# A change to a kernel

A Trainium2 kernel in Tile. Each change is traced through the code before it is run; then its result is given, and at the end why.

## The kernel

This version passes the check below. Parts that the changes do not touch are left out, as marked.

~~~python
from contextlib import ExitStack
import concourse.bass as bass
import concourse.tile as tile
from concourse import mybir
from concourse.masks import make_identity
from concourse._compat import with_exitstack
F32 = mybir.dt.float32
I32 = mybir.dt.int32
AF = mybir.ActivationFunctionType
OP = mybir.AluOpType
AX = mybir.AxisListType
PSUM = bass.MemoryType.PSUM
DRAM = bass.MemoryType.DRAM
P = 128
RADIAL = 50
# ... lines 16 to 48 left out
):
    nc = tc.nc
    N, F = x.shape
    E = src.shape[0]
    NB = (N + P - 1) // P
    NFULL = N // P
    NREM = N - NFULL * P
    CE = 8
    GE = P * CE
    NGF = E // GE
    TAIL = E - NGF * GE
    TP, TCE = 112, 6
    assert F == P and TAIL == TP * TCE and 0 < NREM < P
    NG = NGF + 1
    GROUPS = [(g * GE, P, CE) for g in range(NGF)] + [(NGF * GE, TP, TCE)]
    RW = 2 * F + 1
    ROWS = 50 * P
    assert ROWS >= N + P
    KR = 64
    STEP = CUTOFF / (RADIAL - 1)
    COEFF = -0.5 / STEP ** 2
    dram = ctx.enter_context(tc.tile_pool(name="dram", bufs=1, space=DRAM))
    p_src = dram.tile([NB * P, F], F32, name="p_src")
    p_dst = dram.tile([NB * P, F], F32, name="p_dst")
    t_dst = [dram.tile([ROWS, RW], F32, name=f"t_dst{i}") for i in range(2)]
    t_src = [dram.tile([ROWS, F], F32, name=f"t_src{i}") for i in range(2)]
    row_id = dram.tile([2, E], F32, name="row_id")
    row_lo = dram.tile([2, E], F32, name="row_lo")
    const = ctx.enter_context(tc.tile_pool(name="const", bufs=1))
# ... lines 78 to 91 left out
    before = const.tile([P, P], F32, name="before")
    nc.vector.tensor_scalar(before, cols, part, None, op0=OP.is_lt)
    eps = const.tile([P, 1], F32, name="eps")
# ... lines 95 to 128 left out
    attw = const.tile([P, 3, F], F32, name="attw")
    nc.scalar.dma_start(attw, att_w.rearrange("o (s f) -> o s f", s=3).to_broadcast([P, 3, F]))
    attb = const.tile([P, 1], F32, name="attb")
# ... lines 132 to 139 left out
    with tc.tile_pool(name="init", bufs=1) as init, \
            tc.tile_pool(name="initw", bufs=3) as initw, \
            tc.tile_pool(name="initp", bufs=2, space=PSUM) as initp:
# ... lines 143 to 146 left out
        x_sb = init.tile([P, NB, F], F32, name="x_sb")
# ... lines 148 to 150 left out
        RP = 80
        raw = init.tile([RP, 2, E // RP], I32, name="raw")
# ... lines 153 to 174 left out
        for b0 in range(0, NB, 4):
# ... lines 176 to 183 left out
            pj_sb = initw.tile([P, 4, 2, F], F32, name="pj_sb")
# ... lines 185 to 188 left out
    with tc.tile_pool(name="eload", bufs=2) as eload, \
            tc.tile_pool(name="egat", bufs=3) as egat, \
            tc.tile_pool(name="ework", bufs=2) as ework, \
            tc.tile_pool(name="eout", bufs=6) as eout, \
            tc.tile_pool(name="ep1", bufs=2, space=PSUM) as ep1, \
            tc.tile_pool(name="ep2", bufs=2, space=PSUM) as ep2, \
            tc.tile_pool(name="ep3", bufs=3, space=PSUM) as ep3:
# ... lines 196 to 225 left out
            to = ework.tile([P, 2, CE], F32, name="to")
# ... lines 227 to 235 left out
        def messages(g):
# ... lines 237 to 241 left out
            nc.vector.tensor_reduce(ew3[:n, g, :C], prod[:n, :C], AX.X, OP.add)
            nc.vector.tensor_add(ga[:n, :C], ga[:n, :C], gb[:n, :C])
            h1 = ework.tile([F, CE, P], F32, name="h1")
            for c0 in range(0, C, 4):
# ... lines 246 to 252 left out
                nc.scalar.activation(h1[:, c0:c0 + cc, :n], pa[:, :cc, :n], AF.Silu, bias=bm1c)
# ... lines 254 to 260 left out
            for c in range(C):
# ... lines 262 to 271 left out
                for s, tabs, part_ in ((1, t_dst, sums[:n, :RW]), (0, t_src, sums[:n, RW:])):
                    t = tabs[c % 2]
                    nc.gpsimd.indirect_dma_start(
                        out=t[:, :],
                        out_offset=bass.IndirectOffsetOnAxis(ap=rows[:n, s, c:c + 1], axis=0),
                        in_=part_, in_offset=None, compute_op=OP.add)
# ... lines 278 to 282 left out
    node = ctx.enter_context(tc.tile_pool(name="node", bufs=1))
    x1 = node.tile([P, NB, F], F32, name="x1")
    sup = node.tile([P, NB, F], F32, name="sup")
# ... lines 286 to 288 left out
    stat = ctx.enter_context(tc.tile_pool(name="stat", bufs=1))
    def layernorm(t, tag):
        for b in range(NB):
            st = stat.tile([P, 6], F32, name="st", bufs=4)
            nc.vector.bn_stats(st, t[:, b])
            nc.vector.bn_aggr(mv[:, b], st)
        rstd = stat.tile([P, NB], F32, name="rstd")
        nc.scalar.activation(rstd, mv[:, :, 1], AF.Sqrt, bias=eps)
        nc.vector.reciprocal(rstd, rstd)
        for b in range(NB):
            nc.vector.tensor_scalar(t[:, b], t[:, b], mv[:, b, 0:1], rstd[:, b:b + 1],
                                    op0=OP.subtract, op1=OP.mult)
    CB = 7
    assert NB % CB == 0
    with tc.tile_pool(name="nload", bufs=2) as nload, \
            tc.tile_pool(name="nwork", bufs=2) as nwork, \
            tc.tile_pool(name="np", bufs=1, space=PSUM) as npp:
        for b0 in range(0, NB, 4):
            nb = min(4, NB - b0)
            rs = slice(b0 * P, (b0 + nb) * P)
# ... lines 309 to 315 left out
            nc.vector.reciprocal(rc[:, :nb], rc[:, :nb])
            nc.vector.tensor_mul(sup[:, b0:b0 + nb], agg[:, :nb, F:2 * F],
                                 rc[:, :nb, None].to_broadcast([P, nb, F]))
# ... lines 319 to 336 left out
            nc.scalar.activation(u1[:, :nb], pu[:, :nb], AF.Silu, bias=bu1c)
# ... lines 338 to 340 left out
            nc.vector.tensor_scalar(u2[:, :nb], pv[:, :nb], bu2c, None, op0=OP.add)
# ... lines 342 to 344 left out
            nc.scalar.activation(u3[:, :nb], pw[:, :nb], AF.Silu, bias=bi1c)
            py = npp.tile([P, 4, F], F32, name="py")
# ... lines 347 to 350 left out
            nc.vector.tensor_copy(x1[:, b0:b0 + nb], py[:, :nb])
        layernorm(x1, "a")
        n2 = stat.tile([P, NB], F32, name="n2")
        for b0 in range(0, NB, CB):
            xb = x1[:, b0:b0 + CB]
            for other, to in ((xb, n2), (attw[:, 0:1].to_broadcast([P, CB, F]), a_t[:, 0]),
                              (attw[:, 1:2].to_broadcast([P, CB, F]), a_t[:, 1])):
                sq = nwork.tile([P, CB, F], F32, name="sq")
                nc.vector.tensor_mul(sq, xb, other)
                nc.vector.tensor_reduce(to[:, b0:b0 + CB], sq, AX.X, OP.add)
        pn = stat.tile([P, NB], F32, name="pn")
        nc.scalar.activation(pn, n2, AF.Sqrt)
        nc.vector.tensor_scalar(pn, pn, MIN_NORM, None, op0=OP.max)
        y = stat.tile([P, NB], F32, name="y")
        nc.vector.tensor_scalar(y, pn, CLIP, None, op0=OP.min)
        lp = stat.tile([P, NB], F32, name="lp")
        lm = stat.tile([P, NB], F32, name="lm")
        nc.scalar.activation(lp, y, AF.Ln, bias=1.0, scale=1.0)
        nc.scalar.activation(lm, y, AF.Ln, bias=1.0, scale=-1.0)
        nc.vector.tensor_sub(lp, lp, lm)
        nc.vector.tensor_scalar(lp, lp, 0.5, None, op0=OP.mult)
        y2 = stat.tile([P, NB], F32, name="y2")
        se = stat.tile([P, NB], F32, name="se")
        nc.vector.tensor_mul(y2, y, y)
        nc.vector.tensor_scalar(se, y2, 1.0 / 7, 1.0 / 5, op0=OP.mult, op1=OP.add)
        nc.vector.tensor_mul(se, se, y2)
        nc.vector.tensor_scalar(se, se, 1.0 / 3, None, op0=OP.add)
        nc.vector.tensor_mul(se, se, y2)
        nc.vector.tensor_scalar(se, se, 1.0, None, op0=OP.add)
        nc.vector.tensor_mul(se, se, y)
        near = stat.tile([P, NB], F32, name="near")
# ... lines 382 to 385 left out
        nc.vector.reciprocal(pn, pn)
        nc.vector.tensor_mul(s_log, lp, pn)
        nc.vector.tensor_mul(a_t, a_t, s_log[:, None, :].to_broadcast([P, 2, NB]))
    att_sum = node.tile([P, 2, NB], F32, name="att_sum")
    with tc.tile_pool(name="aload", bufs=2) as aload, \
            tc.tile_pool(name="awork", bufs=2) as awork, \
            tc.tile_pool(name="ap1", bufs=3, space=PSUM) as ap1, \
            tc.tile_pool(name="ap2", bufs=1, space=PSUM) as ap2:
        pS = ap2.tile([P, 2, NB], F32, name="pS")
        for g, (e0, n, C) in enumerate(GROUPS):
            ne = n * C
            los = aload.tile([P, 2, GE], F32, name="los")
            nc.sync.dma_start(los[:, :, :ne], row_lo[:, e0:e0 + ne].partition_broadcast(P))
            ohT = awork.tile([P, 2, CE, P], F32, name="ohT")
# ... lines 400 to 402 left out
            hot = awork.tile([P, CE, 3, NB], F32, name="hot")
            for s in range(2):
                nc.vector.tensor_tensor(
                    hot[:n, :C, 1 - s], cols[:n, None, :NB].to_broadcast([n, C, NB]),
                    hif[:n, s, g, :C, None].to_broadcast([n, C, NB]), op=OP.is_equal)
            lo = awork.tile([P, CE, P], F32, name="lo")
            nc.vector.tensor_tensor(
                lo[:n, :C], cols[:n, None, :].to_broadcast([n, C, P]),
                lof[:n, g, :C, None].to_broadcast([n, C, P]), op=OP.is_equal)
# ... lines 412 to 416 left out
            pick = awork.tile([P, CE, 2, NB], F32, name="pick")
            nc.vector.tensor_mul(pick[:n, :C], pg[:n, :C, :, :NB], hot[:n, :C, 0:2])
            lg = awork.tile([P, CE], F32, name="lg")
            nc.vector.tensor_reduce(lg[:n, :C], pick[:n, :C].rearrange("p c s b -> p c (s b)"),
                                    AX.X, OP.add)
            nc.vector.tensor_add(lg[:n, :C], lg[:n, :C], ew3[:n, g, :C])
            nc.scalar.activation(lg[:n, :C], lg[:n, :C], AF.Sigmoid, bias=attb[:n])
            nc.vector.tensor_mul(hot[:n, :C, 2], hot[:n, :C, 1],
                                 lg[:n, :C, None].to_broadcast([n, C, NB]))
            for c in range(C):
                nc.tensor.matmul(pS, lhsT=lo[:n, c], rhs=hot[:n, c, 1:3],
                                 start=(g == 0 and c == 0), stop=(g == NG - 1 and c == C - 1))
        nc.vector.tensor_copy(att_sum, pS)
    with tc.tile_pool(name="fload", bufs=3) as fload, tc.tile_pool(name="fwork", bufs=2) as fwork:
        rc = stat.tile([P, NB], F32, name="rc")
        nc.vector.tensor_scalar(rc, att_sum[:, 0], 1.0, None, op0=OP.max)
        nc.vector.reciprocal(rc, rc)
        f1 = stat.tile([P, NB], F32, name="f1")
        nc.vector.tensor_scalar(f1, att_sum[:, 1], 1.0, None, op0=OP.add)
        nc.vector.tensor_mul(f1, f1, s_log)
        n2 = stat.tile([P, NB], F32, name="n2b")
        for b0 in range(0, NB, CB):
            sl = slice(b0, b0 + CB)
            fa = fload.tile([P, CB, F], F32, name="fa")
            fb = fload.tile([P, CB, F], F32, name="fb")
            for t, a in zip(t_src, (fa, fb)):
                nc.sync.dma_start(a, t[b0 * P:(b0 + CB) * P].rearrange("(b p) f -> p b f", p=P))
            nc.vector.tensor_add(fa, fa, fb)
            nc.vector.tensor_mul(fa, fa, rc[:, sl, None].to_broadcast([P, CB, F]))
            nc.vector.tensor_add(sup[:, sl], sup[:, sl], fa)
            xs = fwork.tile([P, CB, F], F32, name="xs")
            nc.vector.tensor_mul(xs, x1[:, sl], f1[:, sl, None].to_broadcast([P, CB, F]))
            nc.vector.tensor_add(sup[:, sl], sup[:, sl], xs)
            sq = fwork.tile([P, CB, F], F32, name="sq2")
            nc.vector.tensor_mul(sq, sup[:, sl], sup[:, sl])
            nc.vector.tensor_reduce(n2[:, sl], sq, AX.X, OP.add)
        nrm = stat.tile([P, NB], F32, name="nrm")
        nc.scalar.activation(nrm, n2, AF.Sqrt)
        un = stat.tile([P, NB], F32, name="un")
        nc.vector.tensor_scalar(un, nrm, MIN_NORM, None, op0=OP.max)
        fac = stat.tile([P, NB], F32, name="fac")
        nc.scalar.activation(fac, un, AF.Tanh)
        nc.vector.reciprocal(un, un)
        nc.vector.tensor_mul(fac, fac, un)
        xn = stat.tile([P, NB], F32, name="xn")
        nc.vector.tensor_mul(xn, fac, nrm)
        nc.vector.tensor_scalar(xn, xn, MAXNORM, None, op0=OP.max)
        nc.vector.reciprocal(xn, xn)
        nc.vector.tensor_scalar(xn, xn, MAXNORM, None, op0=OP.mult)
        nc.vector.tensor_mul(fac, fac, xn)
        for b0 in range(0, NB, CB):
            sl = slice(b0, b0 + CB)
            nc.vector.tensor_mul(sup[:, sl], sup[:, sl], fac[:, sl, None].to_broadcast([P, CB, F]))
            nc.vector.tensor_add(x1[:, sl], x1[:, sl], sup[:, sl])
        layernorm(x1, "b")
        nc.sync.dma_start(out[:NFULL * P].rearrange("(b p) f -> p b f", p=P), x1[:, :NFULL])
        nc.sync.dma_start(out[NFULL * P:], x1[:NREM, NFULL])
W = 64
WE = 256
RK = 3
NT = 3
NOW = 1
N_NODE, N_ATT = 18, 73
@with_exitstack
def kernel_body(
    ctx: ExitStack,
    tc: tile.TileContext,
    x: bass.AP,
    src: bass.AP,
    dst: bass.AP,
    edge_attr: bass.AP,
    edge_weight: bass.AP,
    Wm1: bass.AP,
    bm1: bass.AP,
    Wm2: bass.AP,
    bm2: bass.AP,
# ... lines 493 to 502 left out
    att_w: bass.AP,
    att_b: bass.AP,
    out: bass.AP,
):
    nc = tc.nc
    with tc.tile_pool(name="verdict", bufs=1) as verdict:
        bad = verdict.tile([1, 1], I32, name="bad")
        window_path(tc, bad, x, src, dst, edge_attr, edge_weight, Wm1, bm1, Wm2, bm2, Wm3, bm3,
                    Wu1, bu1, Wu2, bu2, Wi1, bi1, Wi2, bi2, att_w, att_b, out)
        again = nc.values_load(bad[0:1, 0:1], min_val=0, max_val=1,
                               skip_runtime_bounds_check_because="it is the result of a comparison")
        with tc.If(again == 1):
            general_path(tc, x, src, dst, edge_attr, edge_weight, Wm1, bm1, Wm2, bm2, Wm3, bm3,
                         Wu1, bu1, Wu2, bu2, Wi1, bi1, Wi2, bi2, att_w, att_b, out)
@with_exitstack
def window_path(ctx, tc, bad, x, src, dst, edge_attr, edge_weight, Wm1, bm1, Wm2, bm2, Wm3, bm3,
                Wu1, bu1, Wu2, bu2, Wi1, bi1, Wi2, bi2, att_w, att_b, out):
    nc = tc.nc
    N, F = x.shape
    E = src.shape[0]
    NB = (N + P - 1) // P
    NFULL = N // P
    NREM = N - NFULL * P
    ROWS = 50 * P
    RROWS = ROWS + P
    KR = 64
    STEP = CUTOFF / (RADIAL - 1)
    COEFF = -0.5 / STEP ** 2
    GE = 4 * WE
    NG = (E + GE - 1) // GE
    NWIN = (E + WE - 1) // WE
    LAST = E - (NWIN - 1) * WE
    TAIL = E - (NG - 1) * GE
    assert F == P and 0 < NREM < P and LAST % 2 == 0 and LAST < WE and WE - LAST <= E
    assert N + GE - TAIL + (NG * 4 - NWIN) * 0 > 0 and N + WE - LAST <= ROWS and NG <= P
    LP = LAST // 2
    def windows(g):
        return min(4, NWIN - 4 * g)
    dram = ctx.enter_context(tc.tile_pool(name="dram", bufs=1, space=DRAM))
    p_src = dram.tile([ROWS, F], F32, name="p_src")
    p_dst = dram.tile([ROWS, F], F32, name="p_dst")
    t_src = [dram.tile([RK * RROWS, F], F32, name=f"t_src{i}") for i in range(NT)]
    x_t = dram.tile([F, NB, P], F32, name="x_t")
    row_lo = dram.tile([2, NG, GE], BF16, name="row_lo")
    const = ctx.enter_context(tc.tile_pool(name="const", bufs=1))
# ... lines 548 to 553 left out
    nc.vector.tensor_scalar(dump, part, float(RK * RROWS - P), None, op0=OP.add)
# ... lines 555 to 557 left out
    pads = const.tile([1, GE - TAIL], I32, name="pads")
    nc.gpsimd.iota(pads, pattern=[[1, GE - TAIL]], base=N, channel_multiplier=0)
    negs = const.tile([1, GE - TAIL], I32, name="negs")
    nc.vector.memset(negs, -1)
# ... lines 562 to 564 left out
    nc.vector.memset(ones, 1.0)
    ones_b = const.tile([P, P], BF16, name="ones_b")
    nc.vector.memset(ones_b, 1.0)
    before = const.tile([P, P], BF16, name="before")
    nc.vector.tensor_scalar(before, cols, part, None, op0=OP.is_lt)
    eps = const.tile([P, 1], F32, name="eps")
# ... lines 571 to 601 stand in the diff
    nc.vector.tensor_scalar(third, part.to_broadcast([P, P]), 3.0, None, op0=OP.is_lt)
    nc.vector.tensor_copy(ones3, third)
    def split3(pool, t, shape, tag):
        parts = []
        for i in range(3):
            b = pool.tile(shape, BF16, name=f"{tag}{i}")
# ... lines 608 to 610 left out
            parts.append(b)
# ... lines 612 to 615 left out
    wu2 = weight(Wu2, "wu2")
    wi1 = weight(Wi1, "wi1")
    wi2 = weight(Wi2, "wi2")
    bu1c = column(bu1, "bu1c")
    bu2c = column(bu2, "bu2c")
    bi1c = column(bi1, "bi1c")
# ... lines 622 to 630 stand in the diff
    row_f = keep.tile([P, 8, NG], F32, name="row_f")
    rel = keep.tile([P, 8, NG], F32, name="rel")
    hif = keep.tile([P, 2, 8, NG], F32, name="hif")
    lof = keep.tile([P, 8, NG], F32, name="lof")
    to_i = keep.tile([P, 8, NG], I32, name="to_i")
    rank_max = keep.tile([P, 8], F32, name="rank_max")
    ew3 = keep.tile([P, 8, NG], F32, name="ew3")
    nodeid = keep.tile([P, 4, NG], F32, name="nodeid")
    base_i = keep.tile([1, 4, NG], I32, name="base_i")
    badc = keep.tile([P, 1], F32, name="badc")
    acc = keep.tile([P, 3, ROWS], F32, name="acc")
# ... lines 642 to 653 stand in the diff
            nc.sync.dma_start(x_sb[:, :full],
# ... lines 655 to 660 stand in the diff
                for i in range(nb):
                    nc.tensor.transpose(pt[:, i], x_sb[:, b0 - lo + i], ident)
                xT = initw.tile([F, 4, P], F32, name="xT")
                nc.vector.tensor_copy(xT[:, :nb], pt[:, :nb])
                nc.scalar.dma_start(x_t[:, b0:b0 + nb], xT[:, :nb])
                pj = initp.tile([P, 4, 2, F], F32, name="pj")
                for i in range(nb):
                    nc.tensor.matmul(pj[:, i], lhsT=xT[:, i], rhs=wm1n, start=True, stop=True)
# ... lines 669 to 685 stand in the diff
        mx = init.tile([NG, 4], F32, name="mx")
        nc.vector.tensor_reduce(mx, dw, AX.X, OP.max)
        gone = init.tile([NG, 4, WE], F32, name="gone")
        nc.vector.tensor_scalar(gone, dw, 0.0, 1e6, op0=OP.is_lt, op1=OP.mult)
        nc.vector.tensor_add(gone, gone, dw)
        base = init.tile([NG, 4], F32, name="base")
        nc.vector.tensor_reduce(base, gone, AX.X, OP.min)
        nc.vector.tensor_sub(mx, mx, base)
        nc.vector.tensor_scalar(base, base, 0.0, float(ROWS - W), op0=OP.max, op1=OP.min)
        wide = init.tile([NG, 1], F32, name="wide")
        nc.vector.tensor_reduce(wide, mx, AX.X, OP.max)
        nc.vector.tensor_scalar(badc[:NG], wide, float(W), None, op0=OP.is_ge)
        pbase = initp.tile([P, 4, P], F32, name="pt")
        basex = init.tile([NG, 4, P], F32, name="basex")
        nc.vector.tensor_copy(basex, base[:, :, None].to_broadcast([NG, 4, P]))
# ... lines 701 to 704 left out
        nc.vector.tensor_scalar(nodeid, pbase[:, :, :NG], part, None, op0=OP.add)
        baseb = init.tile([P, 4, NG], F32, name="baseb")
        nc.vector.tensor_copy(baseb, pbase[:, :, :NG])
        dst_i = init.tile([P, 8, NG], I32, name="dst_i")
        for s, t in enumerate((src_i, dst_i)):
            for h in range(2):
# ... lines 711 to 718 left out
                if s:
                    nc.vector.tensor_sub(
                        rel[:, 4 * h:4 * h + 4].rearrange("p (k c) g -> p k c g", c=2),
                        pi[:, :, :NG].rearrange("p (k c) g -> p k c g", c=2),
                        baseb[:, 2 * h:2 * h + 2, None].to_broadcast([P, 2, 2, NG]))
        nc.vector.tensor_copy(src_f, src_i)
        ti = init.tile([P, 8, NG], I32, name="ti")
        for s, t in enumerate((src_i, dst_i)):
# ... lines 727 to 730 left out
        nc.vector.tensor_scalar(row_f, lof, float(ROWS // P), None, op0=OP.mult)
        nc.vector.tensor_add(row_f, row_f, hif[:, 0])
        nc.vector.tensor_single_scalar(raw, raw, P - 1, OP.bitwise_and)
        for s in range(2):
            rb = init.tile([NG, 4, 2, P], BF16, name="rb", bufs=2)
            nc.vector.tensor_copy(rb, raw[:, s].rearrange("g (k p c) -> g k c p", k=4, c=2))
            nc.scalar.dma_start(row_lo[s], rb.rearrange("g k c p -> g (k c p)"))
        b3 = split3(init, bm2x, [P, F], "bm2s")
        pick3 = init.tile([P, F], F32, name="pick3")
        sum3 = init.tile([P, F], F32, name="sum3")
        for i in range(3):
            is_i = init.tile([P, 1], F32, name=f"is{i}")
            nc.vector.tensor_scalar(is_i, part, float(i), None, op0=OP.is_equal)
            nc.vector.tensor_scalar(pick3 if i else sum3, b3[i], is_i, None, op0=OP.mult)
            if i:
# ... lines 746 to 757 stand in the diff
        t = t_src[0]
        if b >= 2 * NOW:
            n_scatter += 1
            t = t_src[n_scatter % NT]
        nc.gpsimd.indirect_dma_start(
            out=t[:, :], out_offset=bass.IndirectOffsetOnAxis(ap=to_i[:, b, g:g + 1], axis=0),
            in_=rows_, in_offset=None, compute_op=OP.add)
    with tc.tile_pool(name="eload", bufs=2) as eload, \
            tc.tile_pool(name="eattr", bufs=3) as eattr, \
            tc.tile_pool(name="egat", bufs=4) as egat, \
            tc.tile_pool(name="ework", bufs=2) as ework, \
            tc.tile_pool(name="ep1", bufs=2, space=PSUM) as ep1, \
            tc.tile_pool(name="ep2", bufs=2, space=PSUM) as ep2, \
            tc.tile_pool(name="ep3", bufs=2, space=PSUM) as ep3, \
            tc.manual_schedule():
        gas, attrs, ids, feats, hots, hid1, hid2, sums = ({} for _ in range(8))
        def extent(g):
            nk = windows(g)
            ne = min(GE, E - g * GE)
            return nk, ne // WE, ne
        def load(g):
            nk, nf, ne = extent(g)
            e0 = g * GE
            rows = eload.tile([P, GE], I32, name="rows_all")
            near = eload.tile([P, GE], F32, name="near")
            near_i = near.bitcast(I32)
            if nf < nk:
                nc.vector.memset(rows, -1)
                nc.vector.memset(near_i[:KR], -1)
                nc.vector.memset(near[KR:], 0.0)
            nc.sync.dma_start(rows[:, :ne], src[e0:e0 + ne].partition_broadcast(P))
# ... lines 789 to 795 stand in the diff
            if nf < nk:
                nc.vector.memset(attr[:, nf], 0.0)
                nc.sync.dma_start(attr[:LP, nf],
                                  edge_attr[e0 + nf * WE:e0 + ne].rearrange("(p c) f -> p c f", c=2))
# ... lines 800 to 806 stand in the diff
        def gather(g, bs):
            if g >= NG:
                return
            if g not in gas:
                gas[g] = egat.tile([P, 8, F], F32, name="ga")
            for b in bs:
                if b < 2 * windows(g):
                    nc.gpsimd.indirect_dma_start(
                        out=gas[g][:, b], out_offset=None, in_=p_src[:, :],
                        in_offset=bass.IndirectOffsetOnAxis(ap=src_i[:, b, g:g + 1], axis=0))
        def prepare(g, half):
            nk = windows(g)
            rows, near = ids[g]
            if half == 0:
# ... lines 821 to 825 left out
            for b in range(4 * half, min(4 * half + 4, 2 * nk)):
                nc.vector.scalar_tensor_tensor(
                    seen, by_block[:, b // 2, b % 2], src_f[:, b, g:g + 1], before,
                    op0=OP.is_equal, op1=OP.mult, accum_out=rank[:, b:b + 1])
            nb_ = near.rearrange("p (k j c) -> p k c j", k=4, c=2)
            ni_ = near.bitcast(I32).rearrange("p (k j c) -> p k c j", k=4, c=2)
            for k in range(2 * half, min(2 * half + 2, nk)):
                nc.vector.tensor_scalar(feat[:KR, k], ni_[:KR, k], nodeid[:KR, k, g:g + 1], None,
                                        op0=OP.is_equal)
            if half == 0:
                nc.scalar.activation(feat[KR:, :nk], nb_[KR:, :nk], AF.Square, bias=noff[KR:])
                nc.scalar.activation(feat[KR:, :nk], feat[KR:, :nk], AF.Exp, scale=COEFF)
                return
            to = ework.tile([P, 8], F32, name="to")
            nc.vector.tensor_tensor(rank_max[:, :2 * nk], rank_max[:, :2 * nk], rank[:, :2 * nk],
                                    op=OP.max)
            nc.vector.scalar_tensor_tensor(to[:, :2 * nk], rank[:, :2 * nk], float(RROWS),
                                           row_f[:, :2 * nk, g], op0=OP.mult, op1=OP.add)
            nc.vector.tensor_scalar(to_i[:, :2 * nk, g], to[:, :2 * nk], dump, None, op0=OP.min)
            del ids[g]
        def hot_of(g):
            nk = windows(g)
            hot = ework.tile([P, 8, W], F32, name="hot")
            nc.vector.tensor_tensor(
                hot[:, :2 * nk], cols[:, None, :W].to_broadcast([P, 2 * nk, W]),
                rel[:, :2 * nk, g, None].to_broadcast([P, 2 * nk, W]), op=OP.is_equal)
            hots[g] = hot, ework.tile([P, 8, W], BF16, name="hot_b")
        def hot_cast(g):
            hot, hot_b = hots[g]
            nc.scalar.copy(hot_b[:, :2 * windows(g)], hot[:, :2 * windows(g)])
        def weigh(g):
            n = 2 * windows(g)
            prod = ework.tile([P, 8, F], F32, name="prod", bufs=1)
            nc.vector.tensor_mul(prod[:, :n], attrs[g].rearrange("p k c f -> p (k c) f")[:, :n],
                                 attw[:, 2:3].to_broadcast([P, n, F]))
            nc.vector.tensor_reduce(ew3[:, :n, g], prod[:, :n], AX.X, OP.add)
        def part_of(i):
            g, k0 = i // 2, i % 2 * 2
            return g, k0, min(2, windows(g) - k0) if 0 <= g < NG else 0
        def layer1(i):
# ... lines 866 to 872 left out
            for k in range(kk):
                nc.tensor.matmul(pa[:, 2 * k:2 * k + 2], lhsT=lws[(4 * g + k0 + k) % NL],
                                 rhs=feats[g][0][:, k0 + k], start=False, stop=k == kk - 1)
            hid1[i] = ework.tile([F, 4, P], F32, name="h1")
            nc.scalar.activation(hid1[i][:, :2 * kk], pa[:, :2 * kk], AF.Silu, bias=bm1c)
# ... lines 878 to 889 left out
        def sum_up(i):
# ... lines 891 to 895 left out
            at_b = attrs[g].rearrange("p k c f -> p (k c) f")
            ps = ep3.tile([P, 2, 3, W], F32, name="ps")
            for k in range(kk):
                for c in range(2):
                    b = 2 * (k0 + k) + c
                    last = c == 1 and k == kk - 1
# ... lines 902 to 905 left out
                    nc.tensor.matmul(ps[:, k, 2], lhsT=ones_b, rhs=hot_b[:, b],
                                     start=False, stop=last)
            sums[i] = ps
        def add_up(i):
            g, k0, kk = part_of(i)
            if kk <= 0:
                return
            ps = sums.pop(i)
            for k in range(kk):
# ... lines 915 to 938 stand in the diff
                if g < NG and half == 0:
                    hot_of(g)
                if g + 1 < NG:
                    prepare(g + 1, half)
                if g < NG and half == 1:
                    hot_cast(g)
# ... lines 945 to 950 stand in the diff
        while n_late < min(upto, NG):
            g = n_late
            n_late += 1
            nk = windows(g) - NOW
            if nk <= 0:
                continue
            e0 = g * GE + NOW * WE
            ne = min(nk * WE, E - e0)
            nf = ne // WE
            attr = late.tile([P, 4 - NOW, 2, F], F32, name="attr_late")
# ... lines 961 to 963 left out
            if nf < nk:
# ... lines 965 to 967 left out
            for b in range(2 * nk):
                scatter(g, 2 * NOW + b, attr[:, b // 2, b % 2])
    node = ctx.enter_context(tc.tile_pool(name="node", bufs=1))
    x1 = node.tile([P, NB, F], F32, name="x1")
    sup = acc[:, 1].rearrange("p (b f) -> p b f", f=F)
# ... lines 973 to 975 left out
    stat = ctx.enter_context(tc.tile_pool(name="stat", bufs=1))
    def layernorm(t, tag):
        for b in range(NB):
            st = stat.tile([P, 6], F32, name="st", bufs=4)
            nc.vector.bn_stats(st, t[:, b])
            nc.vector.bn_aggr(mv[:, b], st)
        rstd = stat.tile([P, NB], F32, name="rstd")
        nc.scalar.activation(rstd, mv[:, :, 1], AF.Sqrt, bias=eps)
        nc.vector.reciprocal(rstd, rstd)
        for b in range(NB):
            nc.vector.tensor_scalar(t[:, b], t[:, b], mv[:, b, 0:1], rstd[:, b:b + 1],
                                    op0=OP.subtract, op1=OP.mult)
    CB = 7
    assert NB % CB == 0
    with tc.tile_pool(name="nwork", bufs=2) as nwork, \
            tc.tile_pool(name="np", bufs=1, space=PSUM) as npp:
        for b0 in range(0, NB, 4):
            nb = min(4, NB - b0)
            sl = slice(b0 * P, (b0 + nb) * P)
# ... lines 995 to 998 left out
            for i in range(nb):
                bl = slice((b0 + i) * P, (b0 + i + 1) * P)
# ... lines 1001 to 1005 left out
            nc.vector.reciprocal(rc[:, :nb], rc[:, :nb])
            nc.vector.tensor_mul(sup[:, b0:b0 + nb], pm[:, :nb],
                                 rc[:, :nb, None].to_broadcast([P, nb, F]))
            po = npp.tile([F, 4, P], F32, name="po")
            nc.tensor.matmul(po[:, :nb], lhsT=wm3, rhs=acc[:, 0, sl], start=True, stop=False)
            nc.tensor.matmul(po[:, :nb], lhsT=bm3r, rhs=acc[:1, 2, sl], start=False, stop=True)
# ... lines 1012 to 1017 left out
            nc.scalar.activation(u1[:, :nb], pu[:, :nb], AF.Silu, bias=bu1c)
# ... lines 1019 to 1021 left out
            nc.vector.tensor_scalar(u2[:, :nb], pv[:, :nb], bu2c, None, op0=OP.add)
# ... lines 1023 to 1025 left out
            nc.scalar.activation(u3[:, :nb], pw[:, :nb], AF.Silu, bias=bi1c)
            py = npp.tile([P, 4, F], F32, name="py")
# ... lines 1028 to 1031 left out
            nc.vector.tensor_copy(x1[:, b0:b0 + nb], py[:, :nb])
            scatter_late(n_late + 1)
        scatter_late(N_NODE)
        layernorm(x1, "a")
        n2 = stat.tile([P, NB], F32, name="n2")
        for b0 in range(0, NB, CB):
            xb = x1[:, b0:b0 + CB]
            for other, to in ((xb, n2), (attw[:, 0:1].to_broadcast([P, CB, F]), a_t[:, 0]),
                              (attw[:, 1:2].to_broadcast([P, CB, F]), a_t[:, 1])):
                sq = nwork.tile([P, CB, F], F32, name="sq")
                nc.vector.tensor_mul(sq, xb, other)
                nc.vector.tensor_reduce(to[:, b0:b0 + CB], sq, AX.X, OP.add)
        pn = stat.tile([P, NB], F32, name="pn")
        nc.scalar.activation(pn, n2, AF.Sqrt)
        nc.vector.tensor_scalar(pn, pn, MIN_NORM, None, op0=OP.max)
        y = stat.tile([P, NB], F32, name="y")
        nc.vector.tensor_scalar(y, pn, CLIP, None, op0=OP.min)
        lp = stat.tile([P, NB], F32, name="lp")
        lm = stat.tile([P, NB], F32, name="lm")
        nc.scalar.activation(lp, y, AF.Ln, bias=1.0, scale=1.0)
        nc.scalar.activation(lm, y, AF.Ln, bias=1.0, scale=-1.0)
        nc.vector.tensor_sub(lp, lp, lm)
        nc.vector.tensor_scalar(lp, lp, 0.5, None, op0=OP.mult)
        y2 = stat.tile([P, NB], F32, name="y2")
        se = stat.tile([P, NB], F32, name="se")
        nc.vector.tensor_mul(y2, y, y)
        nc.vector.tensor_scalar(se, y2, 1.0 / 7, 1.0 / 5, op0=OP.mult, op1=OP.add)
        nc.vector.tensor_mul(se, se, y2)
        nc.vector.tensor_scalar(se, se, 1.0 / 3, None, op0=OP.add)
        nc.vector.tensor_mul(se, se, y2)
        nc.vector.tensor_scalar(se, se, 1.0, None, op0=OP.add)
        nc.vector.tensor_mul(se, se, y)
        near = stat.tile([P, NB], F32, name="near")
        nc.vector.tensor_scalar(near, y, 0.05, None, op0=OP.is_lt)
        nc.vector.tensor_sub(se, se, lp)
        nc.vector.tensor_mul(se, se, near)
        nc.vector.tensor_add(lp, lp, se)
        nc.vector.reciprocal(pn, pn)
        nc.vector.tensor_mul(s_log, lp, pn)
# ... lines 1071 to 1078 stand in the diff
        pS = ap2.tile([P, 4, NB], F32, name="pS")
        for g in range(NG):
            scatter_late(N_NODE + (g + 1) * N_ATT // NG)
            n = 2 * windows(g)
            los = aload.tile([P, 2, 8, P], BF16, name="los")
            for s in range(2):
                nc.sync.dma_start(los[:, s], row_lo[s, g].partition_broadcast(P))
            ohT = awork.tile([P, 2, 8, P], BF16, name="ohT")
            nc.vector.tensor_scalar(ohT, los, part, None, op0=OP.is_equal)
            hi = awork.tile([P, 8, 2, NB], BF16, name="hi")
            at = awork.tile([P, 8, 4, NB], BF16, name="at")
            for s in range(2):
                nc.vector.tensor_tensor(
                    hi[:, :n, s], cols[:, None, :NB].to_broadcast([P, n, NB]),
                    hif[:, s, :n, g, None].to_broadcast([P, n, NB]), op=OP.is_equal)
            nc.scalar.copy(at[:, :n, 3], hi[:, :n, 0])
            lo = awork.tile([P, 8, P], BF16, name="lo")
            for b in range(n):
                nc.vector.tensor_scalar(lo[:, b], cols_b, lof[:, b, g:g + 1], None, op0=OP.is_equal)
            lg = awork.tile([P, 8], F32, name="lg")
            for b0 in range(0, n, 4):
# ... lines 1100 to 1106 left out
                pick = awork.tile([P, 4, 2, NB], F32, name="pick")
                nc.vector.tensor_mul(pick[:, :nb], pg[:, :nb], hi[:, b0:b0 + nb])
                nc.vector.tensor_reduce(lg[:, b0:b0 + nb],
                                        pick[:, :nb].rearrange("p b s h -> p b (s h)"), AX.X, OP.add)
            nc.vector.tensor_add(lg[:, :n], lg[:, :n], ew3[:, :n, g])
            nc.scalar.activation(lg[:, :n], lg[:, :n], AF.Sigmoid, bias=attb)
            for q, t in enumerate(split3(awork, lg[:, :n], [P, n], "lg")):
                nc.vector.tensor_mul(at[:, :n, q], hi[:, :n, 0],
                                     t[:, :n, None].to_broadcast([P, n, NB]))
            for b in range(n):
                nc.tensor.matmul(pS, lhsT=lo[:, b], rhs=at[:, b],
# ... lines 1118 to 1123 left out
    with tc.tile_pool(name="fload", bufs=3) as fload, tc.tile_pool(name="fwork", bufs=2) as fwork, \
            tc.tile_pool(name="fp", bufs=1, space=PSUM) as fp:
        rmax = stat.tile([P, 1], F32, name="rmax")
        nc.vector.tensor_reduce(rmax, rank_max, AX.X, OP.max)
        nc.vector.tensor_scalar(rmax, rmax, float(RK), None, op0=OP.is_ge)
        nc.vector.tensor_tensor(badc, badc, rmax, op=OP.max)
        pq = fp.tile([1, P], F32, name="pq")
        nc.tensor.matmul(pq, lhsT=badc, rhs=ident, start=True, stop=True)
        nc.vector.tensor_reduce(bad, pq, AX.X, OP.max)
        rc = stat.tile([P, NB], F32, name="rc")
        nc.vector.tensor_scalar(rc, att_sum[:, 0], 1.0, None, op0=OP.max)
        nc.vector.reciprocal(rc, rc)
# ... lines 1136 to 1141 stand in the diff
        for b0 in range(0, NB, CB):
            sl = slice(b0, b0 + CB)
# ... lines 1144 to 1160 stand in the diff
        nc.vector.tensor_scalar(un, nrm, MIN_NORM, None, op0=OP.max)
        fac = stat.tile([P, NB], F32, name="fac")
        nc.scalar.activation(fac, un, AF.Tanh)
        nc.vector.reciprocal(un, un)
        nc.vector.tensor_mul(fac, fac, un)
        xn = stat.tile([P, NB], F32, name="xn")
        nc.vector.tensor_mul(xn, fac, nrm)
        nc.vector.tensor_scalar(xn, xn, MAXNORM, None, op0=OP.max)
# ... lines 1169 to 1180 stand in the diff
        'L0_gnn_Wu1', 'L0_gnn_bu1', 'L0_gnn_Wu2', 'L0_gnn_bu2', 'L0_gnn_Wi1', 'L0_gnn_bi1',
        'L0_gnn_Wi2', 'L0_gnn_bi2', 'L1_gnn_att_w', 'L1_gnn_att_b']
_OUTS = [((6250, 128), 'float32')]
def kernel(**inputs):
    import numpy as _np
    import concourse.bacc as _bacc
# ... lines 1187 to 1191 left out
    for name in _INS:
        a = _np.ascontiguousarray(inputs[name])
        arrays[f"in_{name}_dram"] = a
        args.append(nc.dram_tensor(f"in_{name}_dram", a.shape, _mybir.dt.from_np(a.dtype), kind="ExternalInput").ap())
    for i, (shape, dtype) in enumerate(_OUTS):
        dt = _mybir.dt.from_np(_np.dtype(dtype))
        args.append(nc.dram_tensor(f"out_{i}_dram", shape, dt, kind="ExternalOutput").ap())
# ... lines 1199 to 1203 left out
~~~

## The check

Each version is built for the chip and then run in the instruction-level simulator with its race detector on. The run must end, and the outputs must be finite and agree with the reference within bounds. A version can fail by a data race, a semaphore race, a deadlock, NaN or inf, wrong values, a read of memory that it has not written, or a refusal by the build. The simulator fills memory that was never written with NaN and refuses most reads of bytes that still belong to an earlier tile. Tile gives a tile its slot at its first write; tiles of one tag take their slots in the order in which the code first writes them, while other ready work may be reordered; a deadlock over slots is found when the kernel is built.

## Change 1, to the kernel above

~~~diff
--- before.py
+++ after.py
@@ -571,31 +571,31 @@
     nc.vector.memset(eps, LN_EPS)
     noff = const.tile([P, 1], F32, name="noff")
     nc.vector.tensor_scalar(noff, part, -float(KR), -STEP, op0=OP.add, op1=OP.mult)
+    waiting = []
+    def later(t, w):
+        waiting.append(lambda: nc.gpsimd.dma_start(t, w))
     def weight(w, name):
         t = const.tile([P, F], F32, name=name)
-        nc.scalar.dma_start(t, w)
+        later(t, w)
         return t
     def column(b, name):
         t = const.tile([F, 1], F32, name=name)
-        nc.scalar.dma_start(t, b[:, None])
+        later(t, b[:, None])
         return t
     def row(b, name):
         t = const.tile([1, F], F32, name=name)
-        nc.scalar.dma_start(t, b[None, :])
+        later(t, b[None, :])
         return t
     wm1n = const.tile([P, 2, F], F32, name="wm1n")
     nc.scalar.dma_start(wm1n, Wm1[:2 * F].rearrange("(s k) f -> k s f", s=2))
     NL = 8
-    lws = []
-    for i in range(NL):
-        lw = const.tile([P, F], F32, name=f"lw{i}")
-        nc.vector.memset(lw, 0.0)
-        nc.scalar.dma_start(lw[KR:KR + RADIAL], Wm1[2 * F:])
-        lws.append(lw)
+    lws = [const.tile([P, F], F32, name=f"lw{i}") for i in range(NL)]
+    nc.vector.memset(lws[0], 0.0)
+    later(lws[0][KR:KR + RADIAL], Wm1[2 * F:])
     wm2 = weight(Wm2, "wm2")
     bm1c = column(bm1, "bm1c")
     bm2x = const.tile([P, F], F32, name="bm2x")
-    nc.scalar.dma_start(bm2x, bm2[None, :].to_broadcast([P, F]))
+    later(bm2x, bm2[None, :].to_broadcast([P, F]))
     bm2p = const.tile([P, 4, F], BF16, name="bm2p")
     ones3 = const.tile([P, P], BF16, name="ones3")
     third = const.tile([P, P], F32, name="third")
@@ -622,9 +622,9 @@
     bm3r = row(bm3, "bm3r")
     bi2r = row(bi2, "bi2r")
     attw = const.tile([P, 3, F], F32, name="attw")
-    nc.scalar.dma_start(attw, att_w.rearrange("o (s f) -> o s f", s=3).to_broadcast([P, 3, F]))
+    later(attw, att_w.rearrange("o (s f) -> o s f", s=3).to_broadcast([P, 3, F]))
     attb = const.tile([P, 1], F32, name="attb")
-    nc.scalar.dma_start(attb, att_b[None, :].to_broadcast([P, 1]))
+    later(attb, att_b[None, :].to_broadcast([P, 1]))
     keep = ctx.enter_context(tc.tile_pool(name="keep", bufs=1))
     src_i = keep.tile([P, 8, NG], I32, name="src_i")
     src_f = keep.tile([P, 8, NG], F32, name="src_f")
@@ -642,12 +642,23 @@
     nc.vector.memset(rank_max, 0.0)
     nc.vector.memset(ew3, 0.0)
     nc.vector.memset(badc, 0.0)
+    zrow = const.tile([P, 5 * F], F32, name="zrow")
+    nc.vector.memset(zrow, 0.0)
+    def fills(t):
+        return [(t[r * RROWS:r * RROWS + ROWS].rearrange("(p i r) f -> i p (r f)", p=P, i=10)[i], zrow)
+                for r in range(RK) for i in range(10)]
     with tc.tile_pool(name="init", bufs=1) as init, \
-            tc.tile_pool(name="initw", bufs=2) as initw, \
+            tc.tile_pool(name="initx", bufs=7) as initx, \
+            tc.tile_pool(name="initw", bufs=3) as initw, \
             tc.tile_pool(name="initp", bufs=2, space=PSUM) as initp:
+        raw = init.tile([NG, 2, GE], I32, name="raw")
+        for s, v in enumerate((src, dst)):
+            nc.scalar.dma_start(raw[:NG - 1, s], v[:(NG - 1) * GE].rearrange("(g e) -> g e", e=GE))
+            nc.scalar.dma_start(raw[NG - 1:, s, :TAIL], v[None, (NG - 1) * GE:])
+        x_sbs = []
         for lo in range(0, NB, 7):
             hi = min(lo + 7, NB)
-            x_sb = initw.tile([P, 7, F], F32, name="x_sb")
+            x_sb = initx.tile([P, 7, F], F32, name="x_sb")
             full = min(hi, NFULL) - lo
             if hi > NFULL:
                 nc.vector.memset(x_sb[:, NFULL - lo], 0.0)
@@ -655,6 +666,18 @@
                               x[lo * P:(lo + full) * P].rearrange("(b p) f -> p b f", p=P))
             if hi > NFULL:
                 nc.sync.dma_start(x_sb[:NREM, NFULL - lo], x[NFULL * P:])
+            x_sbs.append(x_sb)
+        for t in (p_src, p_dst):
+            nc.sync.dma_start(t[NB * P:], zrow[:, :F])
+        for s in range(2):
+            nc.scalar.dma_start(raw[NG - 1:, s, TAIL:], (pads, negs)[s])
+        for f in waiting:
+            f()
+        for lw in lws[1:]:
+            nc.vector.tensor_copy(lw, lws[0])
+        for lo in range(0, NB, 7):
+            hi = min(lo + 7, NB)
+            x_sb = x_sbs[lo // 7]
             for b0 in range(lo, hi, 4):
                 nb = min(4, hi - b0)
                 pt = initp.tile([F, 4, P], F32, name="pt")
@@ -669,17 +692,11 @@
                 pj_sb = initw.tile([P, 4, 2, F], F32, name="pj_sb")
                 nc.scalar.copy(pj_sb[:, :nb], pj[:, :nb])
                 for s, t in enumerate((p_src, p_dst)):
-                    nc.sync.dma_start(t[b0 * P:(b0 + nb) * P].rearrange("(b p) f -> p b f", p=P),
-                                      pj_sb[:, :nb, s])
-        zrow = init.tile([P, 10 * F], F32, name="zrow")
-        nc.vector.memset(zrow, 0.0)
-        for t in (p_src, p_dst):
-            nc.sync.dma_start(t[NB * P:], zrow[:, :F])
-        raw = init.tile([NG, 2, GE], I32, name="raw")
-        for s, v in enumerate((src, dst)):
-            nc.scalar.dma_start(raw[:NG - 1, s], v[:(NG - 1) * GE].rearrange("(g e) -> g e", e=GE))
-            nc.scalar.dma_start(raw[NG - 1:, s, :TAIL], v[None, (NG - 1) * GE:])
-            nc.scalar.dma_start(raw[NG - 1:, s, TAIL:], (pads, negs)[s])
+                    last = nc.sync.dma_start(
+                        t[b0 * P:(b0 + nb) * P].rearrange("(b p) f -> p b f", p=P), pj_sb[:, :nb, s])
+        with tc.issue_after(last.ins):
+            for t, z in fills(t_src[0]):
+                nc.sync.dma_start(t, z)
         rawf = init.tile([NG, 2, GE], F32, name="rawf")
         nc.vector.tensor_copy(rawf, raw)
         dw = rawf[:, 1].rearrange("g (k e) -> g k e", e=WE)
@@ -746,12 +763,6 @@
                 nc.vector.tensor_add(sum3, sum3, pick3)
         nc.vector.tensor_copy(bm2p, sum3[:, None].to_broadcast([P, 4, F]))
         nc.vector.memset(acc, 0.0)
-        for t in t_src:
-            for r in range(RK):
-                for i in range(5):
-                    nc.sync.dma_start(
-                        t[r * RROWS:r * RROWS + ROWS].rearrange("(p i r) f -> i p (r f)", p=P, i=5)[i],
-                        zrow)
     n_scatter = 0
     def scatter(g, b, rows_):
         nonlocal n_scatter
@@ -789,7 +800,7 @@
             nc.sync.dma_start(near_i[:KR, :ne], dst[e0:e0 + ne].partition_broadcast(KR))
             nc.sync.dma_start(near[KR:, :ne], edge_weight[e0:e0 + ne].partition_broadcast(KR))
             ids[g] = rows, near
-        def load_late(g):
+        def load_attr(g):
             nk, nf, ne = extent(g)
             e0 = g * GE
             attr = eattr.tile([P, 4, 2, F], F32, name="attr")
@@ -800,7 +811,8 @@
             nc.sync.dma_start(attr[:, :nf], edge_attr[e0:e0 + nf * WE].rearrange(
                 "(k p c) f -> p k c f", k=nf, c=2))
             attrs[g] = attr
-            for k in range(nk):
+        def load_rows(g):
+            for k in range(windows(g)):
                 at = nc.values_load(base_i[0:1, k, g:g + 1], engines=(ET.SP,), min_val=0,
                                     max_val=ROWS - W, skip_runtime_bounds_check_because="clamped")
                 nc.sync.dma_start(lws[(4 * g + k) % NL][:W], p_dst[bass.ds(at, W)])
@@ -915,24 +927,33 @@
                 at = nc.values_load(base_i[0:1, k0 + k, g:g + 1], engines=(ET.DVE,), min_val=0,
                                     max_val=ROWS - W, skip_runtime_bounds_check_because="clamped")
                 nc.vector.tensor_add(acc[:, :, bass.ds(at, W)], acc[:, :, bass.ds(at, W)], ps[:, k])
+        more = [f for t in t_src[1:] for f in fills(t)]
         for g in range(3):
             gather(g, range(8))
+        load_rows(0)
         load(0)
-        load_late(0)
+        load_attr(0)
         load(1)
         prepare(0, 0)
         prepare(0, 1)
         for g in range(NG + 2):
-            now = NOW if g < NG else 0
             for half in range(2):
                 i = 2 * g + half
+                if half == 0 and g + 1 < NG:
+                    load_rows(g + 1)
                 if half == 0 and g + 2 < NG:
                     load(g + 2)
                 if half == 0 and g + 1 < NG:
-                    load_late(g + 1)
+                    load_attr(g + 1)
+                if g > 1:
+                    for t, z in more[:1]:
+                        nc.sync.dma_start(t, z)
+                    del more[:1]
                 gather(g + 3, range(4 * half, 4 * half + 4))
-                for b in range(now * half, now * half + now):
-                    scatter(g, b, attrs[g][:, b // 2, b % 2])
+                for gs in ((g + 1,) if g else (0, 1)):
+                    if gs < NG:
+                        for b in range(NOW * half, NOW * half + NOW):
+                            scatter(gs, b, attrs[gs][:, b // 2, b % 2])
                 layer1(i)
                 layer2(i - 1)
                 add_up(i - 3)
@@ -945,6 +966,7 @@
                     weigh(g)
                 sum_up(i - 2)
     late = ctx.enter_context(tc.tile_pool(name="late", bufs=4))
+    aload = ctx.enter_context(tc.tile_pool(name="aload", bufs=2))
     n_late = 0
     def scatter_late(upto):
         nonlocal n_late
@@ -1071,8 +1093,7 @@
         nc.vector.tensor_mul(a_t, a_t, s_log[:, None, :].to_broadcast([P, 2, NB]))
         a3 = split3(node, a_t, [P, 2, NB], "a3")
     att_sum = node.tile([P, 2, NB], F32, name="att_sum")
-    with tc.tile_pool(name="aload", bufs=2) as aload, \
-            tc.tile_pool(name="awork", bufs=2) as awork, \
+    with tc.tile_pool(name="awork", bufs=2) as awork, \
             tc.tile_pool(name="ap1", bufs=4, space=PSUM) as ap1, \
             tc.tile_pool(name="ap2", bufs=1, space=PSUM) as ap2, \
             tc.manual_schedule(engines={ET.SP, ET.Pool}):
@@ -1136,6 +1157,9 @@
         f1 = stat.tile([P, NB], F32, name="f1")
         nc.vector.tensor_scalar(f1, att_sum[:, 1], 1.0, None, op0=OP.add)
         nc.vector.tensor_mul(f1, f1, s_log)
+        for b in range(NB):
+            nc.vector.scalar_tensor_tensor(sup[:, b], x1[:, b], f1[:, b:b + 1], sup[:, b],
+                                           op0=OP.mult, op1=OP.add)
         n2 = stat.tile([P, NB], F32, name="n2b")
         tabs = [t[r * RROWS:r * RROWS + ROWS].rearrange("(p r) f -> p r f", p=P)
                 for t in t_src for r in range(RK)]
@@ -1144,17 +1168,14 @@
             fa = fload.tile([P, CB, F], F32, name="fa")
             nc.sync.dma_start(fa, tabs[0][:, sl])
             for t in tabs[1:]:
-                fb = fload.tile([P, CB, F], F32, name="fb")
+                fb = fload.tile([P, CB, F], F32, name="fb", bufs=5)
                 nc.sync.dma_start(fb, t[:, sl])
                 nc.vector.tensor_add(fa, fa, fb)
             nc.vector.tensor_mul(fa, fa, rc[:, sl, None].to_broadcast([P, CB, F]))
             nc.vector.tensor_add(sup[:, sl], sup[:, sl], fa)
-            xs = fwork.tile([P, CB, F], F32, name="xs")
-            nc.vector.tensor_mul(xs, x1[:, sl], f1[:, sl, None].to_broadcast([P, CB, F]))
-            nc.vector.tensor_add(sup[:, sl], sup[:, sl], xs)
-            sq = fwork.tile([P, CB, F], F32, name="sq2")
-            nc.vector.tensor_mul(sq, sup[:, sl], sup[:, sl])
-            nc.vector.tensor_reduce(n2[:, sl], sq, AX.X, OP.add)
+            for b in range(b0, b0 + CB):
+                sq = fwork.tile([P, F], F32, name="sq2")
+                nc.scalar.activation(sq, sup[:, b], AF.Square, accum_out=n2[:, b:b + 1])
         nrm = stat.tile([P, NB], F32, name="nrm")
         nc.scalar.activation(nrm, n2, AF.Sqrt)
         un = stat.tile([P, NB], F32, name="un")
@@ -1169,12 +1190,27 @@
         nc.vector.reciprocal(xn, xn)
         nc.vector.tensor_scalar(xn, xn, MAXNORM, None, op0=OP.mult)
         nc.vector.tensor_mul(fac, fac, xn)
-        for b0 in range(0, NB, CB):
-            sl = slice(b0, b0 + CB)
-            nc.vector.tensor_mul(sup[:, sl], sup[:, sl], fac[:, sl, None].to_broadcast([P, CB, F]))
-            nc.vector.tensor_add(x1[:, sl], x1[:, sl], sup[:, sl])
-        layernorm(x1, "b")
-        nc.sync.dma_start(out[:NFULL * P].rearrange("(b p) f -> p b f", p=P), x1[:, :NFULL])
+        s1 = stat.tile([P, NB], F32, name="s1")
+        s2 = stat.tile([P, NB], F32, name="s2")
+        msq = stat.tile([P, NB], F32, name="msq")
+        for lo, hi in ((0, 16), (16, 32), (32, 44), (44, NB)):
+            sl = slice(lo, hi)
+            for b in range(lo, hi):
+                nc.vector.scalar_tensor_tensor(x1[:, b], sup[:, b], fac[:, b:b + 1], x1[:, b],
+                                               op0=OP.mult, op1=OP.add, accum_out=s1[:, b:b + 1])
+                sq = fwork.tile([P, F], F32, name="sq2")
+                nc.scalar.activation(sq, x1[:, b], AF.Square, accum_out=s2[:, b:b + 1])
+            nc.vector.tensor_scalar(s1[:, sl], s1[:, sl], 1.0 / F, None, op0=OP.mult)
+            nc.vector.tensor_mul(msq[:, sl], s1[:, sl], s1[:, sl])
+            nc.vector.scalar_tensor_tensor(s2[:, sl], s2[:, sl], 1.0 / F, msq[:, sl],
+                                           op0=OP.mult, op1=OP.subtract)
+            nc.scalar.activation(s2[:, sl], s2[:, sl], AF.Sqrt, bias=eps)
+            nc.vector.reciprocal(s2[:, sl], s2[:, sl])
+            for b in range(lo, hi):
+                nc.vector.tensor_scalar(x1[:, b], x1[:, b], s1[:, b:b + 1], s2[:, b:b + 1],
+                                        op0=OP.subtract, op1=OP.mult)
+            full = min(hi, NFULL)
+            nc.sync.dma_start(out[lo * P:full * P].rearrange("(b p) f -> p b f", p=P), x1[:, lo:full])
         nc.sync.dma_start(out[NFULL * P:], x1[:NREM, NFULL])
 _INS = ['x', 'src', 'dst', 'edge_attr_128', 'edge_weight',
         'L0_gnn_Wm1', 'L0_gnn_bm1', 'L0_gnn_Wm2', 'L0_gnn_bm2', 'L0_gnn_Wm3', 'L0_gnn_bm3',
~~~

### Trace

1. Hunks in order.
 - `later` queues weight, column and row loads for a GpSimd queue. `lws` becomes one load plus seven copies.
 - `attw`, `attb` are queued too.
 - New `zrow` [P, 5*F] in `const`, `fills(t)`, pool `initx` (bufs 7), `initw` bufs 3; `raw` loads and x loads move up; queued loads run, then copies of `lws[0]`.
 - The `p_src`/`p_dst` stores keep `last`; fills of `t_src[0]` go behind it.
 - The old fill of all three tables is removed.
 - `load_late` splits into `load_attr` and `load_rows`.
 - Edge loop: `load_rows` goes first, `more` spreads the other fills, scatters move to group `g + 1`.
 - `aload` opens earlier.
 - Final part: `f1` product per block, `fb` bufs 5, squares with `accum_out`, layernorm written out, stores in four pieces.

2. Constants. N = 6250, so NB = 49, NFULL = 48, NREM = 106. ROWS = 6400, RROWS = 6528, RK = 3. The input length E is not printed; the general path requires E mod 1024 = 112*6 = 672, and `NG <= P` holds. E = 100000 fits with NG = 98, and is used as an illustration below.

3. Does any weight get read before its queued load? The closures take `t, w` as arguments of `later`, so each keeps its own pair. They run at `for f in waiting: f()`. The first printed reader after it is `b3 = split3(init, bm2x, ...)`. `wm1n` is still loaded directly, ahead of its matmul. Lines 612 to 615 are left out; the printed lines around them are only further `weight` calls. These loads do not cast or transpose, and the Trainium skill allows plain copies from the GpSimd queue.

4. `lws`. `memset(lws[0], 0.0)`, then rows 64 to 113 are loaded, then `nc.vector.tensor_copy(lw, lws[0])` for seven others. The copies follow the load in code, and `load_rows` overwrites rows 0 to 63 later; tile dependencies order all three. Every slot holds zeros in rows 114 to 127, as the full 128-row contraction needs.

5. Init block. `range(0, 49, 7)` gives 7 tiles `x_sb` for 7 buffers, all alive until used: no slot is needed twice. `x_sbs[lo // 7]` gives index 0 to 6. `raw[NG - 1:, s, TAIL:]` takes `pads` and `negs`, written in `const` beforehand. This ordering stands.

6. Fills. 6400 = 128*10*5, so each piece is `[128, 640]`, matching `zrow` 5*128. Ten pieces by three ranks cover one table: 30 writes. `more` has 60 for tables 1 and 2. One goes out per half while `g > 1`, g from 2 to NG + 1; for NG = 98 that is 196 halves, so all 60 are issued. The readers of tables 1 and 2 are scatters with `b >= 2 * NOW`, which occur only in `scatter_late`, after the loop. The edge loop uses b = 0 and 1, so only `t_src[0]`, filled in the init block. The dump rows from 19456 stay unfilled, but `tabs` never reads them.

7. `load_rows(g + 1)` writes slots `(4 * (g + 1) + k) % 8`. These were last used by group g - 1, whose `layer1` calls were at i = 2g - 2 and 2g - 1, earlier in code. `load_rows(0)` reads `p_dst` after its stores and `base_i` after init. The slots are consistent.

8. `attr` with 3 buffers. At iteration g, groups g - 1 (read by `sum_up(2g - 2)`), g and g + 1 are alive. Group g - 2 had its last `sum_up` at i = 2g - 1. The slot is free when `load_attr(g + 1)` writes it, and `attrs[g + 1]` exists before the moved scatter reads it.

9. The other operand of the moved scatter is its index column. `scatter(gs, b, ...)` reads `to_i[:, b, g:g + 1]` with its g equal to gs. Who writes column gs first? The printed writer is `nc.vector.tensor_scalar(to_i[:, :2 * nk, g], to[:, :2 * nk], dump, ...)` in `prepare`, reached only when half is 1, as half 0 returns.

10. By hand. Before the loop, `prepare(0, 0)` and `prepare(0, 1)` write column 0 only.
 - g = 0, half 0: `for gs in ((g + 1,) if g else (0, 1))` gives 0 and 1. `scatter(0, 0)` reads column 0, written. `scatter(1, 0)` reads column 1. The call `prepare(g + 1, half)` comes further down, after `layer1`, `layer2`, `add_up`, `hot_of`, and at half 0 it is `prepare(1, 0)`, which does not write `to_i`.
 - g = 0, half 1: `scatter(1, 1)` again precedes `prepare(1, 1)`, the first write of column 1.
 - g = 50: scatters of group 51 at both halves precede `prepare(51, 1)`, at the end of half 1.
 - g = NG - 2: the same for column NG - 1; at g = NG - 1, gs = NG is skipped.
 So every group from 1 on is scattered by a column not yet computed. In the version before, group g was scattered at iteration g, one iteration after its `prepare`.

11. Could a dependency reorder this? The block is `tc.manual_schedule()`, and a later write cannot feed an earlier read anyway: it becomes a write-after-read. Could an earlier fill of `to_i` exist? The memsets printed after the `keep` tiles are `rank_max`, `ew3`, `badc`; none touches `to_i`. Lines 701 to 704, 711 to 718 and 727 to 730 are left out. Even a fill there would give constant rows and not the real ones, so the sums would be wrong. With no such write, the index is never-written memory, whose NaN bit pattern lies outside the 19584 rows of the table.

12. Remaining places. `aload` opening early changes the space; the total cannot be formed. In the last loop, pieces 0-16, 16-32, 32-44, 44-49 store up to block 48, and the last 106 rows separately. The per-block `scalar_tensor_tensor` uses [P, 1] scalars in SBUF, and `s1`, `s2`, `msq` are written before being read. `E[x^2] - mean^2` in fp32 is ordinary here. Nothing here comes ahead of step 10.

13. Weighing: the moved scatter reads `to_i` column 1 in the first trip, before any printed line writes it, on every schedule. The forecast is a failure as a read of unwritten memory, or the out-of-bounds access its garbage index causes. Wrong values would be the next possibility, if the columns happened to be filled.

Verdict before the run: it reads memory that it has not written, or goes out of bounds (chance of passing: 4 in 100).

### Result

The version read memory that it had not written, or went out of bounds.

~~~text
RuntimeError: Attempt to read data for sbuf tensor to_i_139 (id: 53) accessed memory that's uninitialized
~~~

## Trying a fix

Step 10 found this fault. The tensor `to_i_139` (id 53) in the message is `to_i`, the index tile of the moved scatters. The repair keeps those scatters one iteration early but issues them behind `prepare(g + 1, 1)`, with group 0 scattered behind `prepare(0, 1)`.

~~~diff
--- before.py
+++ after.py
@@ -937,4 +937,6 @@
         prepare(0, 0)
         prepare(0, 1)
+        for b in range(2 * NOW):
+            scatter(0, b, attrs[0][:, b // 2, b % 2])
         for g in range(NG + 2):
             for half in range(2):
@@ -951,8 +953,4 @@
                     del more[:1]
                 gather(g + 3, range(4 * half, 4 * half + 4))
-                for gs in ((g + 1,) if g else (0, 1)):
-                    if gs < NG:
-                        for b in range(NOW * half, NOW * half + NOW):
-                            scatter(gs, b, attrs[gs][:, b // 2, b % 2])
                 layer1(i)
                 layer2(i - 1)
@@ -962,4 +960,7 @@
                 if g + 1 < NG:
                     prepare(g + 1, half)
+                    if half == 1:
+                        for b in range(2 * NOW):
+                            scatter(g + 1, b, attrs[g + 1][:, b // 2, b % 2])
                 if g < NG and half == 1:
                     hot_cast(g)
~~~

Each group is still scattered once with b = 0 and 1, now after its `to_i` column is written and while its `attrs` entry is alive. No tile or buffer is added. The GpSimd queue waits for a Vector result that needs no later gather, so no cycle appears. The remaining risk is a second fault in the init block or the rewritten final part, which the first error may have hidden; it weighs little. Chance of passing: 85 in 100.

The patched version passed the check.

The run confirms that the index columns were the fault and that no second one was hidden. The patched version was not run on a chip. The patch cures it: each column is written before its scatter. The patch gives up the spread over the halves: both scatters of a group now follow the last `prepare` of the trip, with group 0 before the loop.

## Why change 1 failed

An index column must be computed before the scatter that uses it; the rule comes from the code, where `prepare` is the printed writer. Before the change, a whole trip boundary lay between `prepare(g + 1, 1)` and the scatters of that group, so program order alone gave the dependence. Nothing restores it once the lines are swapped, with or without `tc.manual_schedule()`: the later write then has to wait for the earlier read.

A chip (not run) would be harmed: the indirect accumulate would add rows at addresses taken from leftover bytes.

The trace in hindsight. The forecast was right, for the right cause. Steps 9 and 10 decided it, and the patched version bears them out.

Step 3 is false in "The first printed reader after it is `b3 = split3(init, bm2x, ...)`". The next statement after the `waiting` loop, `nc.vector.tensor_copy(lw, lws[0])`, already reads `lws[0]`, whose load was queued by `later`. Its words "only further `weight` calls" also miss that `parts.append(b)` stands just before the omitted lines. Step 6 names only the late scatters as readers of tables 1 and 2; the loads of `fb` from `tabs` in the final part read them too, and these also come after the loop. Step 11's list of memsets printed after the `keep` tiles leaves out those of `zrow`, `x_sb`, `acc`, `rows`, `near_i`, `near` and `attr`, which do not touch `to_i` either. None of these affects the outcome.

Step 11 left open a fill of `to_i` in left-out lines; the result settles that none covered the bytes read. The trace named no second fault, and the patched version showed none.

To carry over. When a software-pipelined loop moves a consumer one group earlier, check every operand, the index column of an indirect DMA included, against the statement and half trip that first writes it for that group.
